# A change to a kernel

A Trainium2 kernel in raw Bass. Each change is traced through the code before it is run; then its result is given, and at the end why.

## The inputs

The reference program's inputs, by name, type and shape:

~~~text
x: float32 [8, 256, 256]
ctx_1024: float32 [8, 256, 256]
L0_xattn_Wq: float32 [256, 256]
L0_xattn_bq: float32 [256]
L0_xattn_Wk: float32 [256, 256]
L0_xattn_bk: float32 [256]
L0_xattn_Wv: float32 [256, 256]
L0_xattn_bv: float32 [256]
L0_xattn_Wo: float32 [256, 256]
L0_xattn_bo: float32 [256]
L0_ffn_router_w1: float32 [256, 128]
L0_ffn_router_w2: float32 [128, 16]
L0_ffn_w1: float32 [16, 256, 512]
L0_ffn_w2: float32 [16, 256, 512]
L0_ffn_w3: float32 [16, 512, 256]
L1_xattn_Wq: float32 [1024, 256]
L1_xattn_bq: float32 [1024]
L1_xattn_Wk: float32 [1024, 256]
L1_xattn_bk: float32 [1024]
L1_xattn_Wv: float32 [1024, 256]
L1_xattn_bv: float32 [1024]
L1_xattn_Wo: float32 [256, 1024]
L1_ffn_router_w: float32 [8, 256]
L1_ffn_w1: float32 [256, 3072]
L1_ffn_w2: float32 [3072, 256]
L2_ffn_ln_gamma: float32 [256]
L2_ffn_ln_beta: float32 [256]
L2_ffn_fc1_q: int32 [256, 1024]
L2_ffn_fc1_scales: float32 [2, 1024]
L2_ffn_fc1_bias: float32 [1024]
L2_ffn_fc2_q: int32 [1024, 256]
L2_ffn_fc2_scales: float32 [8, 256]
L2_ffn_fc2_bias: float32 [256]
L3_xattn_in_proj_weight: float32 [768, 256]
L3_xattn_in_proj_bias: float32 [768]
L3_xattn_out_proj_weight: float32 [256, 256]
L3_xattn_out_proj_bias: float32 [256]
L3_ffn_weight: float32 [256, 256]
L3_ffn_bias: float32 [256]
~~~

## The kernel

This version passes the check below. Parts that the changes do not touch are left out, as marked.

~~~python
from contextlib import ExitStack
import concourse.bass as bass
from concourse import mybir
P = 128
F32 = mybir.dt.float32
F32R = mybir.dt.float32r
I32 = mybir.dt.int32
U32 = mybir.dt.uint32
ALU = mybir.AluOpType
ACT = mybir.ActivationFunctionType
AX = mybir.AxisListType
B, S, D = 8, 256, 256
TILES = B * S // P
# ... lines 14 to 35 left out
def norm_rstd(nc, pool, chip, sem, buf, n, count, at=0):
# ... lines 37 to 58 left out
def norm_buffers(nc, ctx, stage, n):
    buf = Bufs()
    buf.stats = ctx.enter_context(nc.sbuf_tensor(f"{stage}_stats", [P, n, 6], F32))
    buf.mv = ctx.enter_context(nc.sbuf_tensor(f"{stage}_mv", [P, n, 2], F32))
    buf.veps = ctx.enter_context(nc.sbuf_tensor(f"{stage}_veps", [P, n], F32))
    buf.rstd = ctx.enter_context(nc.sbuf_tensor(f"{stage}_rstd", [P, n], F32))
    return buf
def head_attention(nc, chip, stage, w, prefetch):
# ... lines 67 to 100 left out
    with ExitStack() as ctx:
        def sb(name, shape, dt=F32):
            return ctx.enter_context(nc.sbuf_tensor(f"{stage}_{name}", shape, dt))
        def pb(name, shape):
            return ctx.enter_context(nc.psum_tensor(f"{stage}_{name}", shape, F32))
# ... lines 106 to 146 left out
        block = ctx.enter_context(nc.Block())
        @block.sync
        def _(sp):
# ... lines 150 to 153 left out
                    sp.dma_start(ctxT[:, kc, :], chip.ctxT_dram[kc * P:(kc + 1) * P, bass.ds(f * S, S)]).then_inc(sem["ctx"], 16)
            context(0)
            for s in range(chip.x_early, GROUPS):
# ... lines 157 to 189 left out
        @block.tensor
# ... lines 191 to 302 left out
        @block.vector
# ... lines 304 to 388 left out
        @block.scalar
        def _(act):
            def context_high(f):
                act.wait_ge(sem["ctx"], 16 * KC * (f + 1))
# ... lines 393 to 462 left out
        @block.gpsimd
# ... lines 464 to 472 left out
def narrow_head_attention(nc, chip, stage, w, prefetch, late=(), x_rest=(), linear=None, out=None, start=()):
# ... lines 474 to 522 left out
    with ExitStack() as ctx:
        def sb(name, shape, dt=F32):
            return ctx.enter_context(nc.sbuf_tensor(f"{stage}_{name}", shape, dt))
        def pb(name, shape):
            return ctx.enter_context(nc.psum_tensor(f"{stage}_{name}", shape, F32))
# ... lines 528 to 540 left out
        on = sb("on", [P, 2, TB, P])
# ... lines 542 to 569 left out
        block = ctx.enter_context(nc.Block())
        @block.sync
# ... lines 572 to 575 left out
                    sp.dma_start(ctxT[:, kc, :], chip.ctxT_dram[kc * P:(kc + 1) * P, f * S:(f + 1) * S]).then_inc(sem["ctx"], 16)
# ... lines 577 to 612 left out
        @block.tensor
# ... lines 614 to 653 left out
                    pe.wait_ge(sem["on"], n + 1)
# ... lines 655 to 724 left out
        @block.vector
        def _(dve):
# ... lines 727 to 760 left out
                                        rinv[:, u % 2, :].unsqueeze(2).to_broadcast([P, 2 * TB * PPU, HD]), ALU.mult).then_inc(sem["on"], 1)
# ... lines 762 to 791 left out
            def quantise(i, k):
# ... lines 793 to 815 left out
                elif k == 5:
                    dve.wait_ge(sem["v"], i + 1)
                    after(dve, sem["upp"], i)
                    nc.vector.tensor_scalar(grid[:, :, :].bitcast(U32), v[:, :, :].bitcast(U32), EXPONENT, None, ALU.bitwise_and).then_inc(sem["grid"], 1)
# ... lines 820 to 868 left out
        @block.scalar
# ... lines 870 to 879 left out
                act.wait_ge(sem["ctx"], 16 * KC * (f + 1))
# ... lines 881 to 983 left out
        @block.gpsimd
# ... lines 985 to 990 left out
                pool.wait_ge(sem["consts"], 1)
            def output_bias(b):
                if w.bo is not None:
                    if b == 0 and late:
                        pool.wait_ge(sem["late"], 16 * len(late))
                    pool.wait_ge(sem["hn"], b + 1)
                    for j in range(TB):
                        last = nc.gpsimd.tensor_tensor(chip.x[:, b * TB + j, :], chip.x[:, b * TB + j, :], w.bo, ALU.add)
                    last.then_inc(sem["xbias"], 1)
            def context_low(f):
                pool.wait_ge(sem["ctx_hi"], f + 1)
                nc.gpsimd.tensor_tensor(ctx_lo[:, :, :], ctxT[:, :, :], ctx_hi[:, :, :].bitcast(F32), ALU.subtract).then_inc(sem["ctx_lo"], 1)
            def linear_norm(n):
                norm_rstd(nc, pool, chip, l_sem, lb, TB, n)
                if n == B - 1:
                    return
                pool.wait_ge(sem["l_rstd"], n + 1)
                after(pool, sem["v"], n + 1)
                for j in range(TB):
                    last = nc.gpsimd.tensor_scalar(l_hn[:, j, :], chip.x[:, n * TB + j, :], lb.mv[:, j, 0:1], lb.rstd[:, j:j + 1], ALU.subtract, ALU.mult)
                last.then_inc(sem["l_hn"], 1)
            def linear_bias(n):
                pool.wait_ge(sem["l_hn"], n + 1)
                xt = chip.x[:, n * TB:(n + 1) * TB, :]
                nc.gpsimd.tensor_tensor(xt, xt, linear.bias.unsqueeze(1).to_broadcast([P, TB, D]), ALU.add).then_inc(sem["l_xbias"], 1)
            def scale_rows(i):
                pool.wait_ge(sem["up"], i + 1)
                nc.gpsimd.tensor_tensor(up[:, :, :], up[:, :, :], grid[:, :, :], ALU.mult).then_inc(sem["upp"], 1)
                pool.wait_ge(sem["upp"], i + 1)
                nc.gpsimd.tensor_tensor(t_[:, :, :], t_[:, :, :], up[:, :, :], ALU.add).then_inc(sem["step"], 1)
                pool.wait_ge(sem["step"], i + 1)
                after(pool, sem["XTp"], i)
                for j in range(TB):
                    last = nc.gpsimd.tensor_tensor(rows_[:, j, :].rearrange("p (n k) -> p n k", k=BLOCK), t_[:, j, :].rearrange("p (n k) -> p n k", k=BLOCK),
                                                   qscale[:, j * NBLK // TB:(j + 1) * NBLK // TB].unsqueeze(2).to_broadcast([P, NBLK // TB, BLOCK]), ALU.mult)
                last.then_inc(sem["rows_"], 1)
            for T in range(FIRST, LAST + 1):
                for f in range(B):
                    if T == 8 * f + STATS:
                        norm_rstd(nc, pool, chip, sem, nb, TB, f)
                    if T == (8 * f + CTX if f != 0 else FIRST):
                        context_low(f)
                    if T == 8 * f + 4:
                        output_bias(f)
                if T == FIRST and not start:
                    nc.gpsimd.memset(vb[:, :, :, :, :], 1.0).then_inc(sem["ones"], 1)
                for i in ITEMS:
                    if i > 0 and T == item_step(i):
                        linear_norm(i - 1)
                    if i > 0 and T == item_step(i) + 4:
                        linear_bias(i - 1)
                    if i < B and T == item_step(i, 8):
                        scale_rows(i)
def expert_choice_ffn(nc, chip, stage, w, prefetch, heads):
    E, CAP, FF = 16, 64, 512
    RH = 128
    NF = FF // P
    SLOTS = B * CAP // P
    SN = SLOTS * P
    TOP = 8
    GATHERS = 16 * SLOTS
    TOP_STEPS = 2 + 3 * (CAP // TOP) - 1 + 3 + 1
    with ExitStack() as ctx:
        def sb(name, shape, dt=F32):
            return ctx.enter_context(nc.sbuf_tensor(f"{stage}_{name}", shape, dt))
        def pb(name, shape):
            return ctx.enter_context(nc.psum_tensor(f"{stage}_{name}", shape, F32))
        nb = norm_buffers(nc, ctx, stage, TILES)
        hn = sb("hn", [P, TILES, D])
        hT = sb("hT", [P, KC, B * S])
        routerT = sb("routerT", [P, B * S])
        prob = sb("prob", [P, S])
        nmax = sb("nmax", [P, 1])
        rsum = sb("rsum", [P, 1])
        rinv = sb("rinv", [P, 1])
        best = sb("best", [P, CAP])
        place = sb("place", [P, CAP], U32)
        total = sb("total", [P, 1])
        slots = sb("slots", [P, 2, 2, CAP])
        weight = sb("weight", [P, SLOTS, E])
        token = sb("token", [P, SLOTS, E], U32)
        next_token = sb("next_token", [P, 2, SLOTS], U32)
        gather_row = sb("gather_row", [P, 2, SLOTS], U32)
        scatter_row = sb("scatter_row", [P, 2, SLOTS], U32)
        rows = hn[:, 0:2 * SLOTS, :].rearrange("p (q s) d -> p q s d", q=2)
        z = hn[:, 2 * SLOTS:4 * SLOTS, :].rearrange("p (q s) d -> p q s d", q=2)
        rowsT_hi, rowsT_lo = (sb(f"rowsT_{n}", [P, KC, SN], F32R) for n in ("hi", "lo"))
        gate = sb("gate", [P, 2, SN])
        y = sb("y", [P, 2, SN])
        y_hi = sb("y_hi", [P, NF, SN], F32R)
        y_lo = sb("y_lo", [P, NF, SN], F32R)
        W_hi = [w.high, sb("W_hi", [P, 3 * KC * FF], F32R)[:, :]]
        W_lo = w.low
        ps_T = [pb(f"T{kc}", [P, GN]) for kc in range(KC)]
        ps_gate = [pb(f"gate{i}", [P, SN]) for i in range(2)]
        ps_value = [pb(f"value{i}", [P, SN]) for i in range(2)]
        ps_z = [pb(f"z{i}", [P, 2, D]) for i in range(2)]
        ps_hidden, ps_logit, ps_slot = ps_gate[0], ps_z[0], ps_T[0]
        sem = stage_semaphores(nc, chip, stage,
                   "stats aggr veps rstd hn hTp hT hidden routerT logit top next nmax exp slotp slot "
                   "saved heads_hi heads_lo rows_due gathered0 gathered1 rowsTp rowsT up gate y y_hi y_lo rowsT_lo W_hi W_lo down weighted added wload raw")
        gathered = (sem["gathered0"], sem["gathered1"])
        def matrix(words, n):
# ... lines 1094 to 1100 stand in the diff
            for g in range(GROUPS):
                sp.wait_ge(sem["hn"], g + 1)
                sp.dma_start(chip.h_rows.rearrange("(t p) d -> p t d", p=P)[:, g * GT:(g + 1) * GT, :],
                             hn[:, g * GT:(g + 1) * GT, :]).then_inc(sem["saved"], 16)
            def load(e):
                sp.wait_ge(sem["W_lo"], 3 * e)
                sp.dma_start(w.raw, chip.experts_dram[bass.ds(e * P, P), :]).then_inc(sem["raw"], 16)
            load(1)
            prefetch(sp, sem["wload"])
            with sp.Fori(2, E) as e:
                load(e)
            sp.wait_ge(sem["saved"], 16 * (1 + GROUPS))
            sp.wait_ge(sem["added"], GATHERS * (E - 1))
            for s in range(chip.x_early):
                sp.wait_ge(chip.landed[s], 16)
                sp.dma_start(chip.x[:, s * GT:(s + 1) * GT, :], chip.x_rows.rearrange("(t p) d -> p t d", p=P)[:, s * GT:(s + 1) * GT, :]).then_inc(chip.x_back[s], 16)
        @block.tensor
        def _(pe):
            def transpose_h(g):
                pe.wait_ge(sem["hn"], g + 1)
                for kc in range(KC):
                    after(pe, sem["hT"], (g - 1) * KC + kc + 1)
                    for j in range(GT):
                        last = nc.tensor.transpose(ps_T[kc][:, j * P:(j + 1) * P], hn[:, g * GT + j, kc * P:(kc + 1) * P], chip.ident[:, :])
                    last.then_inc(sem["hTp"], 1)
            def hidden(g):
                pe.wait_ge(sem["hT"], (g + 1) * KC)
                after(pe, sem["routerT"], g)
                for kc in range(KC):
                    last = nc.tensor.matmul(ps_hidden[:, :], w.router1[:, kc, :], hT[:, kc, g * GN:(g + 1) * GN], start=(kc == 0), stop=(kc == KC - 1))
                last.then_inc(sem["hidden"], 1)
            def logits(g):
                pe.wait_ge(sem["routerT"], g + 1)
                for b in range(g * GT // TB, (g + 1) * GT // TB):
                    at = (B - 1 - b) * E
                    last = nc.tensor.matmul(ps_logit[:, 0, :], w.router2[:, at:at + P], routerT[:, b * S:(b + 1) * S], start=(b == 0), stop=(b == B - 1))
                if g == GROUPS - 1:
                    last.then_inc(sem["logit"], 1)
            def transpose_slots():
                pe.wait_ge(sem["top"], TOP_STEPS)
                for i in range(2):
                    last = nc.tensor.transpose(ps_slot[:, i * P:(i + 1) * P], slots[:, i, :, :], chip.ident[:, :])
                last.then_inc(sem["slotp"], 1)
            def transpose_rows(e, q, i):
                pe.wait_ge(gathered[q], GATHERS * (i + 1))
                for kc in range(KC):
                    after(pe, sem["rowsT_lo"], (e - 1) * KC + kc + 1)
                    for s in range(SLOTS):
                        last = nc.tensor.transpose(ps_T[kc][:, s * P:(s + 1) * P], rows[:, q, s, kc * P:(kc + 1) * P], chip.ident[:, :])
                    last.then_inc(sem["rowsTp"], 1)
            def up(e, q):
                pe.wait_ge(sem["W_lo"], 3 * (e + 1))
                pe.wait_ge(sem["rowsT_lo"], (e + 1) * KC)
                for f in range(NF):
                    after(pe, sem["y"], e * NF + f - 1)
                    for n, ps in enumerate((ps_gate, ps_value)):
                        for kc in range(KC):
                            for i, (W, h) in enumerate(three(matrix(W_hi[q], n), matrix(W_lo[q], n), rowsT_hi, rowsT_lo)):
                                last = nc.tensor.matmul(ps[f % 2][:, :], W[:, kc, f * P:(f + 1) * P], h[:, kc, :],
                                                        start=(kc == 0 and i == 0), stop=(kc == KC - 1 and i == 2))
                        last.then_inc(sem["up"], 1)
            def down(e, q):
                def product(s, fs):
                    for f in fs:
                        if s == 0 or f == NF - 1:
                            pe.wait_ge(sem["y_lo"], e * NF + f + 1)
                        for i, (h, W) in enumerate(three(y_hi, y_lo, matrix(W_hi[q], 2), matrix(W_lo[q], 2))):
                            last = nc.tensor.matmul(ps_z[s // 2][:, s % 2, :], h[:, f, s * P:(s + 1) * P], W[:, f, :],
                                                    start=(f == 0 and i == 0), stop=(f == NF - 1 and i == 2))
                    return last
                after(pe, sem["weighted"], e * 2 - 1)
                product(0, range(NF - 1))
                after(pe, sem["weighted"], e * 2)
                product(2, range(NF - 1))
                product(0, [NF - 1])
                product(1, range(NF)).then_inc(sem["down"], 1)
                product(2, [NF - 1])
                product(3, range(NF)).then_inc(sem["down"], 1)
            def pair_of(i, more):
                for q in range(2):
# ... lines 1181 to 1186 left out
            for g in range(1, GROUPS):
# ... lines 1188 to 1191 left out
            hidden(GROUPS - 1)
            logits(GROUPS - 2)
            logits(GROUPS - 1)
# ... lines 1195 to 1201 left out
        @block.vector
        def _(dve):
# ... lines 1204 to 1291 left out
            for g in range(GROUPS):
                if g + 1 < GROUPS:
# ... lines 1294 to 1303 left out
        @block.scalar
        def _(act):
# ... lines 1306 to 1353 left out
            for g in range(1, GROUPS):
                keep_hT(g)
                keep_hidden(g - 1)
            keep_hidden(GROUPS - 1)
# ... lines 1358 to 1364 left out
        @block.gpsimd
        def _(pool):
# ... lines 1367 to 1369 left out
            def gather(q):
                for s in range(SLOTS):
                    nc.gpsimd.indirect_dma_start(rows[:, q, s, :], None, chip.h_rows,
                                                 bass.IndirectOffsetOnAxis(ap=gather_row[:, q, s:s + 1], axis=0)).then_inc(gathered[q], 16)
            def scatter(q, last=False):
                for s in range(SLOTS):
                    if last and s % 2 == 0:
                        pool.wait_ge(sem["weighted"], 2 * E - 1 + s // 2)
                    nc.gpsimd.indirect_dma_start(chip.x_rows, bass.IndirectOffsetOnAxis(ap=scatter_row[:, q, s:s + 1], axis=0),
                                                 chip.z_last[:, s, :] if last else z[:, q, s, :], None, compute_op=ALU.add).then_inc(chip.landed[s] if last else sem["added"], 16)
            def pair_of(i, more):
                for q in range(2):
# ... lines 1382 to 1393 left out
                    if more or q == 0:
                        rows_of(scatter_row, 1 - q).then_inc(sem["rows_due"], 1)
                    scatter(q, not more and q == 1)
            for g in range(GROUPS):
# ... lines 1398 to 1401 left out
            rows_of(scatter_row, 0).then_inc(sem["rows_due"], 1)
            pool.wait_ge(sem["rows_due"], 3)
            pool.wait_ge(sem["saved"], 16 * (1 + GROUPS))
# ... lines 1405 to 1408 left out
def context_attention(nc, chip, stage, prefetch, w, q):
    with ExitStack() as ctx:
        def sb(name, shape, dt=F32):
            return ctx.enter_context(nc.sbuf_tensor(f"{stage}_{name}", shape, dt))
        def pb(name, shape):
            return ctx.enter_context(nc.psum_tensor(f"{stage}_{name}", shape, F32))
# ... lines 1415 to 1429 left out
        block = ctx.enter_context(nc.Block())
        @block.sync
# ... lines 1432 to 1450 left out
        @block.tensor
# ... lines 1452 to 1494 left out
        @block.vector
# ... lines 1496 to 1550 left out
        @block.scalar
# ... lines 1552 to 1581 left out
        @block.gpsimd
# ... lines 1583 to 1590 left out
GT = 4
GN = GT * P
GROUPS = TILES // GT
def quantised_front(nc, chip, ctx, stage, w):
# ... lines 1595 to 1597 left out
    def sb(name, shape, dt=F32):
        return ctx.enter_context(nc.sbuf_tensor(f"{stage}_{name}", shape, dt))
    def pb(name, shape):
        return ctx.enter_context(nc.psum_tensor(f"{stage}_{name}", shape, F32))
# ... lines 1602 to 1656 left out
def quantised_ffn(nc, chip, stage, w, prefetch, q):
    F = 1024
    NF = F // P
    with ExitStack() as ctx:
        def sb(name, shape, dt=F32):
            return ctx.enter_context(nc.sbuf_tensor(f"{stage}_{name}", shape, dt))
        def pb(name, shape):
            return ctx.enter_context(nc.psum_tensor(f"{stage}_{name}", shape, F32))
# ... lines 1665 to 1677 left out
        block = ctx.enter_context(nc.Block())
        @block.sync
        def _(sp):
            prefetch(sp, sem["wload"])
        @block.tensor
        def _(pe):
# ... lines 1684 to 1710 left out
            with pe.Fori(1, GROUPS - 1) as g:
# ... lines 1712 to 1714 left out
            down(GROUPS - 1)
        @block.vector
        def _(dve):
# ... lines 1718 to 1727 left out
            def group(g):
# ... lines 1729 to 1733 left out
                if g + 1 < GROUPS:
                    q.low_h(dve, g + 1)
                if g + 2 < GROUPS:
# ... lines 1737 to 1741 left out
            for g in range(GROUPS):
                group(g)
        @block.scalar
        def _(act):
# ... lines 1746 to 1755 left out
            with act.Fori(0, GROUPS - 1) as g:
                q.keep_hT(act, g + 1)
                keep_y(g + 1)
        @block.gpsimd
        def _(pool):
# ... lines 1761 to 1769 left out
            with pool.Fori(1, GROUPS) as g:
# ... lines 1771 to 1773 left out
def top2_experts(nc, chip, stage, w, prefetch):
# ... lines 1775 to 1778 left out
    NCH = sum(WIDTHS) // P
    NP = 2 * TILES
    NT = NP + E - 1
    NROW, NZ, NQ = 6, 4, 2
    PIECES = 12
    POOL_PIECES = 6
    EQ = 4
    PAIRS = 2 * B * S
    with ExitStack() as ctx:
        def sb(name, shape, dt=F32):
            return ctx.enter_context(nc.sbuf_tensor(f"{stage}_{name}", shape, dt))
        def pb(name, shape):
            return ctx.enter_context(nc.psum_tensor(f"{stage}_{name}", shape, F32))
        stats = sb("stats", [P, TILES, 6])
        mv = sb("mv", [P, TILES, 2])
        veps = sb("veps", [P, TILES])
        rstd = sb("rstd", [P, TILES])
        hn = sb("hn", [P, TILES, D])
        hT = chip.spare_words.rearrange("p (q k s) -> p q k s", q=2, k=KC)
        W2_hi = sb("W2_hi", [P, NCH * D], F32R)
        route = sb("route", [P, 384])
        ones = sb("ones", [P, P])
        score = sb("score", [P, TILES, E])
        key = sb("key", [P, TILES, E])
        rest = sb("rest", [P, TILES, E])
        best = sb("best", [P, 2, TILES])
        keymax = sb("keymax", [P, 2, TILES])
        onehot = sb("onehot", [P, 2, TILES, E])
        both = sb("both", [P, TILES, E])
        total = sb("total", [P, TILES])
        inv = sb("inv", [P, TILES])
        count = [sb(f"count{i}", [P, 8 + TILES, E]) for i in range(2)]
        above = sb("above", [P, E, TILES])
        span = [sb(f"span{i}", [P, 4 + E]) for i in range(2)]
        pos = sb("pos", [P, TILES, E])
        prod = sb("prod", [P, 2, TILES, E])
        slot = sb("slot", [P, NP])
        slot_int = sb("slot_int", [P, NP], I32)
        digit_int = sb("digit_int", [P, 2, NP], I32)
        digit = sb("digit", [P, 2, NP])
        col = sb("col", [P, NP, P], F32R)
        tile_of = sb("tile_of", [P, NP, 2, NT], F32R)
        owned = sb("owned", [P, NT])
        pair = sb("pair", [P, NT])
        pair_row = sb("pair_row", [P, NT], U32)
        token_row = sb("token_row", [P, NT], U32)
        ended = sb("ended", [P, NT, E])
        expert = sb("expert", [P, NT])
        over = sb("over", [P, NT])
        wide = sb("wide", [P, NT])
        unit = sb("unit", [P, NT], I32)
        rows = hn[:, 0:NROW, :]
        rowsT_hi, rowsT_lo = (sb(f"rowsT_{n}", [P, NQ, KC, P], F32R) for n in ("hi", "lo"))
        relu = sb("relu", [P, NQ, FF])
        scoreT = relu
        sq = sb("sq", [P, NQ, FF])
        y_hi, y_lo = (sb(f"y_{n}", [P, NQ, NFT, P], F32R) for n in ("hi", "lo"))
        z = sb("z", [P, NZ, D])
        ps_T = [pb(f"T{i}", [P, GN]) for i in range(2)]
        ps_u = [pb(f"u{i}", [P, FF]) for i in range(2)]
        ps_y = [pb(f"y{i}", [P, NFT, P]) for i in range(2)]
        ps_z = [pb(f"z{i}", [P, BANK]) for i in range(2)]
        ps_rank, ps_total = (ps_z[1][:, k * P:(k + 1) * P].rearrange("p (t e) -> p t e", e=E) for k in range(2))
        ps_pair = ps_y[0][:, :, :].rearrange("p f s -> p (f s)")[:, 0:2 * NT].rearrange("p (k t) -> p k t", k=2)
        sem = stage_semaphores(nc, chip, stage,
                   "consts late cleared stats aggr veps rstd hn saved hTp hT routed score top both rank W_hi W_lo_pool W_lo_dve col pair rows table "
                   "gathered0 gathered1 gathered2 gathered3 gathered4 gathered5 hT_last scoreT scorep rowsTp rowsT rowsT_lo up relu sq yTp y_hi y_lo down z")
        gathered = [sem[f"gathered{k}"] for k in range(NROW)]
        scattered = chip.scattered
        W1_hi, W1_lo = w.W1_hi, w.W1_lo
        W2_lo = w.W2_lo.rearrange("p f d -> p (f d)")
        c_col, c_tri = route[:, 0:P], route[:, P:2 * P]
        c_step, c_tile = route[:, 256:272], route[:, 272:272 + NT]
        c_pair = route[:, 311:311 + NP]
        c_spare, c_zero = route[:, 343:343 + NT], route[:, 382:383]
        def three(a_hi, a_lo, b_hi, b_lo):
            return (a_hi, b_hi), (a_hi, b_lo), (a_lo, b_hi)
        def piece(n):
            if n < PIECES // 2:
                cols = slice(n * BANK, (n + 1) * BANK)
# ... lines 1859 to 1865 stand in the diff
            for part in prefetch.late_parts:
                prefetch.part(sp, sem["late"], part)
            sp.wait_ge(sem["cleared"], 1)
            sp.dma_start(chip.pair_rows[PAIRS:PAIRS + P, :], z[:, 0, :]).then_inc(sem["saved"], 16)
            for g in range(GROUPS):
                sp.wait_ge(sem["hn"], g + 1)
                for i in range(2):
                    half = chip.pair_rows[i * B * S:(i + 1) * B * S, :].rearrange("(t p) d -> p t d", p=P)
                    sp.dma_start(half[:, g * GT:(g + 1) * GT, :], hn[:, g * GT:(g + 1) * GT, :]).then_inc(sem["saved"], 16)
        @block.tensor
        def _(pe):
            def transpose_h(g):
                pe.wait_ge(sem["hn"], g + 1)
                for kc in range(KC):
                    after(pe, sem["hT"], (g - 1) * KC + kc + 1)
                    for j in range(GT):
                        last = nc.tensor.transpose(ps_T[kc][:, j * P:(j + 1) * P], hn[:, g * GT + j, kc * P:(kc + 1) * P], chip.ident[:, :])
                    last.then_inc(sem["hTp"], 1)
            def router(g):
                if g < GROUPS - 1:
                    pe.wait_ge(sem["hT"], (g + 1) * KC)
                else:
                    pe.wait_ge(sem["hT"], g * KC + 1)
                    pe.wait_ge(sem["hT_last"], 1)
                for kc in range(KC):
                    last = nc.tensor.matmul(ps_u[g % 2][0:E, :], w.router[:, kc, :], hT[:, g % 2, kc, :], start=(kc == 0), stop=(kc == KC - 1))
                last.then_inc(sem["routed"], 1)
            def transpose_scores(g):
                pe.wait_ge(sem["scoreT"], g + 1)
                for j in range(GT):
                    last = nc.tensor.transpose(ps_y[g % 2][:, j, :], scoreT[:, g % 2, j * P:(j + 1) * P], chip.ident[:, :])
                last.then_inc(sem["scorep"], 1)
            def rank():
                pe.wait_ge(sem["both"], 1)
                pe.wait_ge(sem["cleared"], 2)
                nc.tensor.matmul(ps_total, ones[:, :], both[:, :, :], start=True, stop=True)
                nc.tensor.matmul(ps_rank, c_tri, both[:, :, :], start=True, stop=True).then_inc(sem["rank"], 1)
            def invert():
                for c in range(NP):
                    if c % (NP // EQ) == 0:
                        pe.wait_ge(sem["col"], c // (NP // EQ) + 1)
                    last = nc.tensor.matmul(ps_pair, col[:, c, :], tile_of[:, c, :, :], start=(c == 0), stop=(c == NP - 1))
                last.then_inc(sem["pair"], 1)
            def transpose_rows(t):
                pe.wait_ge(gathered[t % NROW], 16 * (t // NROW + 1))
                for kc in range(KC):
                    last = nc.tensor.transpose(ps_T[t % 2][:, kc * P:(kc + 1) * P], rows[:, t % NROW, kc * P:(kc + 1) * P], chip.ident[:, :])
                last.then_inc(sem["rowsTp"], 1)
            def up(t, at):
                pe.wait_ge(sem["rowsT_lo"], t + 1)
                after(pe, sem["relu"], t - 1)
                for kc in range(KC):
                    for i, (h, W) in enumerate(three(rowsT_hi, rowsT_lo, W1_hi, W1_lo)):
                        last = nc.tensor.matmul(ps_u[t % 2][:, :], h[:, t % NQ, kc, :], W[:, kc, bass.ds(at * (2 * P), FF)],
                                                start=(kc == 0 and i == 0), stop=(kc == KC - 1 and i == 2))
                last.then_inc(sem["up"], 1)
            def transpose_y(t):
                pe.wait_ge(sem["sq"], t + 1)
                after(pe, sem["y_lo"], t - 1)
                for f in range(NFT):
                    last = nc.tensor.transpose(ps_y[t % 2][:, f, :], sq[:, t % NQ, f * P:(f + 1) * P], chip.ident[:, :])
                last.then_inc(sem["yTp"], 1)
            def down(t, at):
                pe.wait_ge(sem["y_lo"], t + 1)
                after(pe, sem["z"], t - 1)
                for f in range(NFT):
                    for i, (h, W) in enumerate(three(y_hi, y_lo, W2_hi, W2_lo)):
                        last = nc.tensor.matmul(ps_z[t % 2][:, 0:D], h[:, t % NQ, f, :], W[:, bass.ds(at * (2 * D) + f * D, D)],
                                                start=(f == 0 and i == 0), stop=(f == NFT - 1 and i == 2))
                last.then_inc(sem["down"], 1)
            for g in range(GROUPS):
                transpose_h(g)
                router(g)
                if g > 0:
                    transpose_scores(g - 1)
            transpose_scores(GROUPS - 1)
            rank()
            invert()
            transpose_rows(0)
            pe.wait_ge(sem["table"], 1)
# ... lines 1946 to 1958 left out
        @block.vector
        def _(dve):
# ... lines 1961 to 2063 left out
            for g in range(GROUPS):
                normalise(g)
                if g + 2 < GROUPS:
# ... lines 2067 to 2069 left out
            dve.wait_ge(sem["hTp"], GROUPS * KC)
# ... lines 2071 to 2107 left out
        @block.scalar
        def _(act):
            def keep_hT(g):
                after(act, sem["routed"], g - 1)
                for kc in range(KC if g < GROUPS - 1 else 1):
# ... lines 2113 to 2143 left out
            for g in range(GROUPS):
                keep_hT(g)
                if g + 1 < GROUPS:
                    high_weights(3 * g + 3)
                keep_scoreT(g)
                if g + 1 < GROUPS:
# ... lines 2150 to 2162 left out
        @block.gpsimd
        def _(pool):
# ... lines 2165 to 2191 left out
            pool.wait_ge(sem["hn"], GROUPS)
            for n in range(POOL_PIECES):
                low_weights(n)
            pool.wait_ge(sem["saved"], 16 * (1 + 2 * GROUPS))
# ... lines 2196 to 2251 left out
        for dst, src in dmas:
            sp.dma_start(dst, src).then_inc(sem, 16)
        return len(dmas)
    prefetch = Weights()
    prefetch.first = lambda sp, sem: fetch(sp, sem, [(w.q1, a["L2_q1"].rearrange("(k p) f -> p k f", p=P)), (w.s1, a["L2_s1"].partition_broadcast(P)),
                                                     (w.gamma, a["L2_gamma"]), (w.beta, a["L2_beta"])])
    prefetch.rest = lambda sp, sem: fetch(sp, sem, [(w.q2, a["L2_q2"].rearrange("(f p) d -> p f d", p=P)), (w.s2, a["L2_s2"].partition_broadcast(P)),
                                                    (w.b1, a["L2_b1"]), (w.b2, a["L2_b2"].partition_broadcast(P))])
    return w, prefetch
def load_choice(a, at, parts):
    w = Weights()
    FF = 512
    words = 3 * KC * FF
    w.raw = at[:, 0:words]
    w.low = [parts[:, (1 + q) * words:(2 + q) * words] for q in range(2)]
    w.high = parts[:, 3 * words:4 * words]
    at = at[:, 4 * words:]
    w.router1 = at[:, 0:KC * P].rearrange("p (k f) -> p k f", k=KC)
    w.router2, w.first_row = at[:, KC * P:KC * P + 240], at[:, KC * P + 240:KC * P + 244].bitcast(U32)
    def fetch(sp, sem):
        dmas = [(w.router1, a["L0_router1"].rearrange("(k p) f -> p k f", p=P)), (w.router2, a["L0_router2"]), (w.first_row, a["first_row"])]
        dmas.append((w.raw, a["L0_experts"][0:P, :]))
        for dst, src in dmas:
            sp.dma_start(dst, src).then_inc(sem, 16)
        return len(dmas)
    return w, fetch
def load_top2(a, at, parts, high):
    w = Weights()
    NF = a["L1_W1"].shape[1] // P
    w.W1_hi = high[:, 0:KC * NF * P].rearrange("p (k f) -> p k f", k=KC)
    w.W1 = at[:, 0:KC * NF * P].rearrange("p (k f) -> p k f", k=KC)
    w.W2 = at[:, KC * NF * P:KC * NF * P + NF * D].rearrange("p (f d) -> p f d", d=D)
    w.W1_lo = parts[:, 0:KC * NF * P].rearrange("p (k f) -> p k f", k=KC)
    w.W2_lo = parts[:, KC * NF * P:KC * NF * P + NF * D].rearrange("p (f d) -> p f d", d=D)
    at = at[:, KC * NF * P + NF * D:]
    w.router, w.countdown = at[:, 0:KC * 8].rearrange("p (k e) -> p k e", k=KC), at[:, KC * 8:KC * 8 + 8]
    def fetch(sp, sem, dmas):
        for dst, src in dmas:
            sp.dma_start(dst, src).then_inc(sem, 16)
        return len(dmas)
    prefetch = Weights()
    prefetch.behind = lambda sp, sem: fetch(sp, sem, [(w.W1, a["L1_W1"].rearrange("(k p) f -> p k f", p=P))])
    W2 = a["L1_W2"].rearrange("(f p) d -> p f d", p=P)
    each = NF // (B - 2)
    prefetch.part = lambda sp, sem, i: fetch(sp, sem, [(w.W2[:, i * each:(i + 1) * each, :], W2[:, i * each:(i + 1) * each, :])])
    prefetch.early_parts = 4
    prefetch.late_parts = range(4, B - 2)
    prefetch.beside = lambda sp, sem: fetch(sp, sem, [
        (w.router, a["L1_router"].rearrange("(k p) e -> p k e", p=P)),
        (w.countdown, a["countdown"].partition_broadcast(P))])
    return w, prefetch
def load_block_quantised(a, at):
    w = Weights()
    w.W = at[:, 0:TB * D].rearrange("p (o d) -> p o d", d=D)
    w.bias = at[:, TB * D:TB * D + D]
    w.work = at[:, 1024:1024 + 9 * TB * D].rearrange("p (n j d) -> p n j d", n=9, j=TB)
    def fetch(sp, sem):
        sp.dma_start(w.W, a["L3_W"].rearrange("(o p) d -> p o d", p=P)).then_inc(sem, 16)
        sp.dma_start(w.bias, a["L3_bias"].partition_broadcast(P)).then_inc(sem, 16)
        return 2
    return w, fetch
def build(nc, a, out):
    with ExitStack() as ctx:
        def sb(name, shape, dt=F32):
            return ctx.enter_context(nc.sbuf_tensor(name, shape, dt))
        def area(name, words):
            at = -(-nc.sbuf_base // 32) * 32
            return sb(name, [P, words]), nc.alloc_sbuf_tensor_at(f"{name}_parts", [P, words], F32R, offset=at)
        chip = Chip()
        chip.sems = SemaphoreReuse()
        chip.x = sb("x_tok", [P, TILES, D])
        chip.ctxT_dram, chip.ctx_dram = a["ctxT"], a["ctx"]
        chip.experts_dram = a["L0_experts"]
        chip.x_rows = nc.dram_tensor("x_rows", (B * S, D), F32).ap()
        chip.h_rows = nc.dram_tensor("h_rows", (B * S, D), F32).ap()
        chip.pair_rows = nc.dram_tensor("pair_rows", (2 * B * S + P, D), F32).ap()
        chip.y_rows = nc.dram_tensor("y_rows", (2 * B * S + (2 * TILES + 7) * P, D), F32).ap()
        chip.route_dram = a["route"]
        chip.x_early = 2
        chip.x_back = [nc.alloc_semaphore(name=f"x_back{s}") for s in range(GROUPS)]
        chip.y_back = [nc.alloc_semaphore(name=f"y_back{b}") for b in range(B)]
        chip.ident = sb("ident", [P, P])
        chip.minus_half = sb("minus_half", [P, TILES])
        area_even, even_parts = area("area_even", 9728)
        area_odd, odd_parts = area("area_odd", 12288 + 500)
        chip.landed = [nc.alloc_semaphore(name=f"landed{s}") for s in range(GROUPS)]
        chip.z_last = area_odd[:, 9216:9216 + GROUPS * D].rearrange("p (s d) -> p s d", d=D)
        chip.scattered = [nc.alloc_semaphore(name=f"scattered{k}") for k in range(4)]
        chip.all_scattered = [16 * len(range(k, 2 * TILES + 7, 4)) for k in range(4)]
        chip.spare_words = area_even[:, 6144:8192]
        chip.pair_out = area_even[:, 0:2 * TILES * D].rearrange("p (i t d) -> p i t d", i=2, d=D)
        chip.share = area_even[:, 2 * TILES * D + 512:2 * TILES * D + 512 + 2 * TILES].rearrange("p (i t) -> p i t", i=2)
        def fetch_pairs(queue, f):
            for i in range(2):
                half = chip.y_rows[i * B * S:(i + 1) * B * S, :].rearrange("(t p) d -> p t d", p=P)
                queue.dma_start(chip.pair_out[:, i, f * TB:(f + 1) * TB, :], half[:, f * TB:(f + 1) * TB, :]).then_inc(chip.y_back[f], 16)
        chip.fetch_pairs = fetch_pairs
        w1, fetch1 = load_choice(a, area_odd, odd_parts)
        w3, fetch3 = load_top2(a, area_odd, odd_parts, even_parts)
        w5, prefetch5 = load_quantised(a, area_odd, odd_parts)
        w7, fetch7 = load_block_quantised(a, area_odd)
        w0, fetch0 = load_heads(a, "L0_", 256, area_even, even_parts)
        w2, fetch2 = load_heads(a, "L1_", 1024, area_even, even_parts, odd_parts)
        w6, fetch6 = load_heads(a, "L3_", 256, area_even, even_parts)
        x_tiles = a["x"].rearrange("(t p) d -> p t d", p=P)
        rows = lambda name: a["L0_" + name].rearrange("(k p) e -> p k e", p=P)
        start = [("k_raw", w0.WkT, rows("WkT")), ("k_raw", w0.bk, a["L0_bk"]), ("x_first", chip.x[:, 0:TB, :], x_tiles[:, 0:TB, :]),
                 ("q_raw", w0.WqT, rows("WqT")), ("ident", chip.ident[:, :], a["ident"]), ("q_raw", w0.bq, a["L0_bq"]), ("v_raw", w0.WvT, rows("WvT"))]
        stages = [lambda: narrow_head_attention(nc, chip, "a0", w0, fetch1, w0.late, [(chip.x[:, TB:2 * TB, :], x_tiles[:, TB:2 * TB, :]),
                                                                                               (chip.x[:, 2 * TB:, :], x_tiles[:, 2 * TB:, :])],
                                                start=start),
                  lambda: expert_choice_ffn(nc, chip, "f1", w1, fetch2, {"k": (w2.WkT, w2.Wk_hi, w2.Wk_lo), "q": (w2.WqT, w2.Wq_hi, w2.Wq_lo),
                                                                         "v": (w2.WvT, w2.Wv_hi, w2.Wv_lo), "bq": w2.bq, "scale": 64 ** -0.5,
                                                                         "loads": 16 * (5 + len(w2.late))}),
                  lambda: head_attention(nc, chip, "a2", w2, fetch3),
                  lambda: top2_experts(nc, chip, "f3", w3, fetch3),
                  lambda: context_attention(nc, chip, "a4", prefetch5, w5, front5()),
                  lambda: quantised_ffn(nc, chip, "f5", w5, fetch6, front5()),
                  lambda: narrow_head_attention(nc, chip, "a6", w6, fetch7, linear=w7, out=out)]
        with ExitStack() as shared:
            fronts = []
            def front5():
                if not fronts:
                    fronts.append(quantised_front(nc, chip, shared, "f5", w5))
                return fronts[0]
            for stage in stages[:-1]:
                chip.sems.next_stage()
                stage()
        chip.sems.next_stage()
        stages[-1]()
def arrays_of(i):
    import numpy as np
    f = {k: np.asarray(v) for k, v in i.items()}
    c = np.ascontiguousarray
    a = {"x": f["x"].reshape(B * S, D), "ctxT": c(f["ctx_1024"].reshape(B * S, D).T), "ctx": f["ctx_1024"].reshape(B * S, D), "ident": np.eye(P, dtype=np.float32)}
    def heads(prefix, Wq, Wk, Wv, Wo, bq, bk, bv, bo):
        E = Wq.shape[0]
        hd = E // 16
        if hd == 16:
            chunk, half, d, pair = np.meshgrid(np.arange(E // P), np.arange(2), np.arange(hd), np.arange(4), indexing="ij")
            order = ((2 * (4 * chunk + pair) + half) * hd + d).reshape(-1)
            Wq, bq, Wk, bk = Wq[order], bq[order], Wk[order], bk[order]
        bv = c(bv.reshape(-1, P).T)
        for n, m in (("WqT", Wq), ("WkT", Wk), ("WvT", Wv), ("WoT", Wo)):
            a[prefix + n] = c(m.T)
        a[prefix + "bq"], a[prefix + "bk"] = c(bq.reshape(-1, P).T), c(bk.reshape(-1, P).T)
        a[prefix + "bv"] = bv
        if bo is not None:
            a[prefix + "bo"] = bo
    g = lambda n: f["L0_xattn_" + n]
    heads("L0_", g("Wq"), g("Wk"), g("Wv"), g("Wo"), g("bq"), g("bk"), g("bv"), g("bo"))
    g = lambda n: f["L1_xattn_" + n]
    heads("L1_", g("Wq"), g("Wk"), g("Wv"), g("Wo"), g("bq"), g("bk"), g("bv"), None)
    W, b = f["L3_xattn_in_proj_weight"], f["L3_xattn_in_proj_bias"]
    heads("L3_", W[0:D], W[D:2 * D], W[2 * D:], f["L3_xattn_out_proj_weight"], b[0:D], b[D:2 * D], b[2 * D:], f["L3_xattn_out_proj_bias"])
    g = lambda n: f["L2_ffn_" + n]
    a["L2_q1"], a["L2_q2"], a["L2_s1"], a["L2_s2"], a["L2_b2"] = g("fc1_q"), g("fc2_q"), g("fc1_scales"), g("fc2_scales"), g("fc2_bias")
    a["L2_b1"], a["L2_gamma"], a["L2_beta"] = (c(g(n).reshape(-1, P).T) for n in ("fc1_bias", "ln_gamma", "ln_beta"))
    g = lambda n: f["L0_ffn_" + n]
    a["L0_experts"] = np.concatenate([c(g(n).reshape(16, -1, P, g(n).shape[2]).transpose(0, 2, 1, 3)).reshape(16 * P, -1)
                                      for n in ("w1", "w2", "w3")], axis=1)
    a["L0_router1"], a["L0_router2"] = g("router_w1"), np.pad(g("router_w2"), ((0, 0), (P - 16, P - 16)))
    a["first_row"] = np.array([[(2 * s + p // 64) * S for s in range(4)] for p in range(P)], np.uint32)
    g = lambda n: f["L1_ffn_" + n]
    a["L1_W1"], a["L1_W2"], a["L1_router"] = g("w1"), g("w2"), c(g("router_w").T)
    p, t = np.arange(P)[:, None], np.arange(39)[None, :]
# ... lines 2418 to 2436 left out
~~~

## The check

Each version is built for the chip and then run in the instruction-level simulator with its race detector on. The run must end, and the outputs must be finite and agree with the reference within bounds. A version can fail by a data race, a semaphore race, a deadlock, NaN or inf, wrong values, a read of memory that it has not written, or a refusal by the build. The simulator fills memory that was never written with NaN and refuses most reads of bytes that still belong to an earlier tile.

## Change 1, to the kernel above

~~~diff
--- before.py
+++ after.py
@@ -1094,7 +1094,7 @@
             return words[:, n * KC * FF:(n + 1) * KC * FF].rearrange("p (k f) -> p k f", k=(KC, KC, NF)[n])
         def three(a_hi, a_lo, b_hi, b_lo):
             return (a_hi, b_hi), (a_hi, b_lo), (a_lo, b_hi)
-        block = ctx.enter_context(nc.Block())
+        block = ctx.enter_context(nc.Block(no_gpsimd_drain=True))
         @block.sync
         def _(sp):
             sp.dma_start(chip.x_rows.rearrange("(t p) d -> p t d", p=P), chip.x[:, :, :]).then_inc(sem["saved"], 16)
@@ -1859,7 +1859,7 @@
                 return w.W1[:, :, cols], W1_hi[:, :, cols], W1_lo[:, :, cols]
             c = (n - PIECES // 2) * 4
             return w.W2[:, c:c + 4, :], W2_hi[:, c * D:(c + 4) * D].rearrange("p (f d) -> p f d", d=D), w.W2_lo[:, c:c + 4, :]
-        block = ctx.enter_context(nc.Block())
+        block = ctx.enter_context(nc.Block(no_gpsimd_drain=True))
         @block.sync
         def _(sp):
             sp.dma_start(route[:, :], chip.route_dram).then_inc(sem["consts"], 16)
~~~

### Trace

1. Hunks, in the diff's order.
   - Hunk 1, `expert_choice_ffn` (stage f1): `nc.Block()` becomes `nc.Block(no_gpsimd_drain=True)`. No buffer, bank, shape, index or count is edited. What lies near it is Pool's work at the end of f1: the gathers into `rows`, and the scatters from `z` and `chip.z_last` counted on `added` and `chip.landed`.
   - Hunk 2, `top2_experts` (stage f3): the same flag. Near it are the gathers on `gathered0..5` and the scatters counted on `chip.scattered`, with `z`, `pair_row` and `token_row`.

2. Meaning of the flag. By its name, Pool's drain at the block's end is left out; the drains of the other engines and the joining of the engines are not named by it. The Trainium skill's PSUM page says that a trailing sequencer instruction only shows earlier ones dispatched, while a drain waits for the engine to go idle. So the question is which Pool work can still be running after the block, and whether anything else orders it.

3. f1, gathers. `GATHERS = 16 * SLOTS`, with SLOTS = 8*64/128 = 4, is 64. PE waits `gathered[q]` for `GATHERS * (i + 1)`: pair 0 waits for 64, pair 3 for 256, pair 7 for 512. With E = 16 there are eight pairs, so `transpose_rows` waits for the last full count on each parity. Its output feeds `up`, `down` and `weighted`. No gather can outlive the block.

4. f1, ordinary scatters. All but the final expert increment `sem["added"]`: 15 experts times 64 is 960. SP executes `sp.wait_ge(sem["added"], GATHERS * (E - 1))`, also 960. Full DMA counts mean landed data, so the stage-local `z` has no reader left, and a later reuse of the semaphore number cannot meet a late increment.

5. f1, the final scatter. `scatter(q, not more and q == 1)` reads `chip.z_last[:, s, :]` and increments `chip.landed[s]`, for s = 0..3. SP waits for `chip.landed[s]` at 16 for s = 0 and 1, since `chip.x_early = 2`. Slots 2 and 3 may therefore still be moving when the stage ends. Is their source freed? `z_last` is words 9216..10239 of `area_odd`, allocated in `build` and not in the stage's stack, so leaving f1 does not free it. Are their semaphores recycled? They come from `nc.alloc_semaphore` in `build`, outside `stage_semaphores`. Is x_rows read early? a2's SP loop is `for s in range(chip.x_early, GROUPS)`, exactly s = 2, 3; its body is left out, as is the place where a2 refills that part of `area_odd`.

6. f1, the index operand. `scatter_row[:, 1, 2:4]` is stage-local. Could a2 overwrite it before Pool has generated those descriptors? Pool waits `weighted` to 2*E - 1 + s//2, that is 31 for s = 0 and 32 for s = 2. SP's wait on `landed[1]` proves slots 0 and 1, not slots 2 and 3. The gap is the issue of two scatters on one FIFO queue; Pool must also reach the end of its block before the engines can join. The printed lines show no overlapping early writer in a2. This stays a risk without a demonstrated conflict.

7. f1, Pool arithmetic. `rows_of(scatter_row, ...)` increments `rows_due`, and Pool waits for such counts before use (`pool.wait_ge(sem["rows_due"], 3)` at the start). The later waits are left out. The final operations are the scatters themselves, not stores into stage buffers.

8. f3, gathers. There are NT = 32 + 8 - 1 = 39 tiles if E is 8, matching `2 * TILES + 7`. PE waits `gathered[t % NROW]` for 16*(t//6 + 1): tile 0 waits for 16, tile 20 for 64, tile 38 for 112. Every gather is consumed before its transpose and before the stage's last products.

9. f3, scatters. `chip.all_scattered` is 160, 160, 160 and 144 (10, 10, 10 and 9 tiles). Both lists live on `chip`, so their counts survive the stage. The last four scatters read stage-local `z`, a possible hazard if a4 writes there before they finish. `z` is the last SBUF buffer of a large stage, above `hn`, `W2_hi`, `col` and `tile_of`. a4's allocations, f3's closing lines and the waits on `all_scattered` are left out, so no overlap is shown.

10. Weighing. No operand, space or count changes, and no wait loses its increment, so a deadlock or a refusal has no support. Almost all asynchronous Pool work is closed by full-count semaphores, and the work that crosses stages uses chip-level semaphores and, in f1, a chip-level source. The riskiest access is the tail scatter of each stage reading stage-local words: `scatter_row` in f1, `z` in f3. For f1's data, `chip.z_last` and `chip.landed[s]` close it; for f3 the closing wait is unseen. The forecast is a pass, with a data race at a stage boundary as the main alternative.

Verdict before the run: it passes the check (chance of passing: 66 in 100).

### Result

The version failed with a data race.

~~~text
RaceCondition: Single-core race (core 0)
WRITE(a2_k_lo) without proper synchronization with prior op READ(f1_scatter_row) that updates landed2 to 16, but this WRITE only waited on landed2 >= 0.
Prior Instruction I-5899 :  PL DMACopy out=[dt.float32@x_rows_set:[[256, 2048], [1, 256]]] in=[dt.float32@area_odd_set+9728:[[12788, 128], [1, 256]], dt.uint32@f1_scatter_row_set+6:[[8, 128], [1, 1]], R[Pool_last_index_5897]] queue=qPoolDynamic mode=Copy oob_is_err=True cce_op=AluOpType.add single_packet=False ant_dge_precooked=False  update:S[landed2]+=16
Current Instruction I-8381 : ACT Activation out=[dt.float32r@a2_k_lo_set+256:[[4096, 64], [512, 8], [1, 256]]] in=[dt.float32@ident_set:[[128, 64], [0, 8], [0, 2], [1, 128]], 0, 0, 0] func=ActivationFunctionType.Copy  update:S[a2_zeros]++1
~~~

## Trying a fix

Step 6 raised this risk: word 6 of `f1_scatter_row` is `scatter_row[:, 1, 2]`, counted on `landed2`, and `a2_k_lo` reuses its bytes. Hunk 1 removed the ordering. SP's printed end can await `landed` 2 and 3; f3's likewise needs `chip.all_scattered` for step 9's `z` and the scatter indices.

~~~diff
--- before.py
+++ after.py
@@ -1115,4 +1115,6 @@
                 sp.wait_ge(chip.landed[s], 16)
                 sp.dma_start(chip.x[:, s * GT:(s + 1) * GT, :], chip.x_rows.rearrange("(t p) d -> p t d", p=P)[:, s * GT:(s + 1) * GT, :]).then_inc(chip.x_back[s], 16)
+            for s in range(chip.x_early, GROUPS):
+                sp.wait_ge(chip.landed[s], 16)
         @block.tensor
         def _(pe):
@@ -1873,4 +1875,6 @@
                     half = chip.pair_rows[i * B * S:(i + 1) * B * S, :].rearrange("(t p) d -> p t d", p=P)
                     sp.dma_start(half[:, g * GT:(g + 1) * GT, :], hn[:, g * GT:(g + 1) * GT, :]).then_inc(sem["saved"], 16)
+            for k in range(4):
+                sp.wait_ge(chip.scattered[k], chip.all_scattered[k])
         @block.tensor
         def _(pe):
~~~

SP now joins the block's end only after every final scatter has read its source and index and landed, so later stages can reuse those bytes. Both flags stay. The new counts are 16 for each `landed` and 160, 160, 160, 144 for `scattered`; a deadlock would need f3's left-out scatters to count otherwise. The remaining risk is Pool arithmetic or a reused semaphore that the drain alone ordered in left-out lines. Chance of passing: 80 in 100.

The patched version passed the check.

The run confirms that waiting for `landed` 2 and 3 cures f1's race; the patched version was not run on a chip. "f3's likewise needs" is a guess at left-out lines: no message named f3, and its hunk was not tested alone, so the patch may over-order. It gives up the overlap of f1's last scatters, and likely f3's, with the next stage. A wait in a2 before its first write to `scatter_row`'s old bytes could be narrower; it was not tried, and a2's lines that would show which write comes first are left out.

## Why change 1 failed

The rule is the message's: the write needs synchronization with the DMA's index read. The kernel passed without the flag, so in it the drain of Pool at the end of f1's block ordered that read before a2. The Trainium skill's PSUM page says dispatch is not completion, so leaving the block does not by itself show the index read. Harm on a chip is unclear, and it was not run.

The trace in hindsight. Step 6 reached the place and then let it go with "The printed lines show no overlapping early writer in a2". That demanded a named writer, although `scatter_row = sb(...)` inside f1's stack already shows that the words are handed back, and a2 allocates its own buffers through the same kind of stack.

It also leaned on Pool having to leave its block, which without a drain does not order the index read.

Step 5 had the decisive count: SP waits for `landed` 0 and 1 in f1, not for 2 and 3. It rightly found that the source and the semaphores outlive f1, but the index is a third operand with a shorter life. Step 10 named `scatter_row` as f1's riskiest access and a data race at a stage boundary as the main alternative, both rightly, but then let `chip.z_last` and `chip.landed[s]` close "f1's data", although in the failing version neither protected the index, and forecast a pass.

The f3 tail on `z` named in step 9 is unproved: no run reported it, and the patched version adds waits there, so its pass does not show whether f3 needed them.

To carry over. When a Pool drain at a block's end is removed, list every operand of the Pool work that may still be in flight, an indirect DMA's index included, and check that something, such as a wait on that DMA's own semaphore, orders each access before the next conflicting one. A buffer that outlives the stage needs this too if a later stage refills it.
